# Causal multi-head attention followed by top-two routed gated experts

A Trainium2 kernel in raw Bass, and a series of changes to it. Each change is traced through the code, then its result is given.

The attention part walks 16 batches of four head groups, and every engine runs its own queue over the same token list `ORDER`, built from `SLOT`. For each group the tensor engine writes masked scores into `sa`, the vector engine reduces them to `neg_max`, and a transpose and two DMAs place those values in row `MROW` of `q_stack`. Shifted scores then pass through `st`, `ACT.Exp`, Pool's causal masking of `probs` and the `PV` matmuls into `pv`, and Pool's `ON` scales the transposed result by `r_den` and `wsum`. A later part routes each token to two experts, runs blocks of gathered rows through pipelined `stages`, and adds the weighted results to `x_all`. Within each block, counting semaphores order the engines' queues and the DMAs against one another.

## The inputs

The reference program's inputs, by name, type and shape:

~~~text
L0_attn_x: float32 [16, 512, 128]
L0_attn_W_qkv: float32 [16, 128, 24]
L0_attn_W_out: float32 [16, 8, 128]
L0_ffn_Wr: float32 [128, 8]
L0_ffn_br: float32 [8]
L0_ffn_Wi: float32 [8, 128, 512]
L0_ffn_bi: float32 [8, 512]
L0_ffn_Wg: float32 [8, 128, 512]
L0_ffn_bg: float32 [8, 512]
L0_ffn_Wo: float32 [8, 512, 128]
L0_ffn_bo: float32 [8, 128]
L0_ffn_gamma: float32 [8, 128]
L0_ffn_beta: float32 [8, 128]
~~~

## The kernel

This version passes the check below. Parts that the changes do not touch are left out, as marked.

~~~python
import concourse.bass as bass
from concourse import mybir
from contextlib import ExitStack
def attention_and_routed_experts(nc, x, w_qkv, w_out, wr, br, wi, bi, wg, bg, wo, bo, gamma, beta, out,
                                 BATCHES=16):
    F32, F32R, BF16, I32 = mybir.dt.float32, mybir.dt.float32r, mybir.dt.bfloat16, mybir.dt.int32
    ALU, ACT, AX = mybir.AluOpType, mybir.ActivationFunctionType, mybir.AxisListType
    B, S, D = x.shape
    NH, _, HD3 = w_qkv.shape
    HD = HD3 // 3
    E, _, F = wi.shape
    P = 128
    NT = S // P
    G = 4
    NG = NH // G
    GROUPS_ALL = BATCHES * NG
    R = 32
    TERMS = 3
    C = TERMS + 1
    MROW = TERMS
    SCALE = float(HD) ** -0.5
    LN_EPS, EXPERT_EPS = 1e-5, 1e-12
    MASK = -1e10
    ctx = ExitStack()
    with ctx:
        part = ctx
        def sb(name, shape, dt=F32):
            return part.enter_context(nc.sbuf_tensor(name, shape, dt))
        def pb(name, shape, dt=F32):
            return part.enter_context(nc.psum_tensor(name, shape, dt))
        def sem(name):
            return ctx.enter_context(nc.semaphore(name))
        xn2_d = nc.dram_tensor("xn2_scratch", (BATCHES * S, D), F32).ap()
        q_d = nc.dram_tensor("q_scratch", (NH * HD, C, S), F32).ap()
        k_d = nc.dram_tensor("k_scratch", (NH * HD, C, S), F32).ap()
        max_d = nc.dram_tensor("max_scratch", (2, G, S), F32).ap()
        att_d = nc.dram_tensor("att_scratch", (2, 2, NH, S // HD, 4 * HD), F32).ap()
# ... lines 38 to 62 left out
        k_lo = sb("k_lo", [P, S], F32R)
        q_stack = sb("q_stack", [P, NG, S], F32R)
        k_pad = sb("k_pad", [P, NH, S], F32R)
        v_aug = sb("v_aug", [P, 2, NT, NH, R])
        neg_max = sb("neg_max", [P, 2, G, NT], F32R)
        neg_maxT = sb("neg_maxT", [G * NT, 2, P])
        PT_OFF = [0, 512, 1024, 896]
        PT_COLS = 1280
# ... lines 71 to 77 left out
        mv2 = sb("mv2", [P, NT, 2])
        rstd2 = sb("rstd2", [P, NT])
        nmean2 = sb("nmean2", [P, NT])
        xn2 = sb("xn2", [P, NT, D])
        xn2T = sb("xn2T", [P, S])
        sa = pb("sa", [P, 2, 2, S])
        st = pb("st", [P, 2, S])
        pv = pb("pv", [P, S])
# ... lines 86 to 91 left out
        var1_done, nmean1_done, rstd1_done, ln1_done = (sem("var1_done"), sem("nmean1_done"), sem("rstd1_done"),
                                                        sem("ln1_done"))
        var2_done, nmean2_done, rstd2_done, ln2_done = (sem("var2_done"), sem("nmean2_done"), sem("rstd2_done"),
                                                        sem("ln2_done"))
        misc_written = sem("misc_written")
        xT_done, hi_done, lo_done, vaug_done = sem("xT_done"), sem("hi_done"), sem("lo_done"), sem("vaug_done")
        zT_done, logits_done = sem("zT_done"), sem("logits_done")
        qk_stored = sem("qk_stored")
        stacked = [sem(f"stacked{g}") for g in range(NG)]
        max_stored = sem("max_stored")
        max_landed = [sem(f"max_landed{g}") for g in range(NG)]
        sa_written, sa_read = sem("sa_written"), sem("sa_read")
        maxT_written, maxT_done = sem("maxT_written"), sem("maxT_done")
        st_written, exp_done, masked = sem("st_written"), sem("exp_done"), sem("masked")
        pv_written, pv_read = sem("pv_written"), sem("pv_read")
        rden_done, rscale_done, on_done = sem("rden_done"), sem("rscale_done"), sem("on_done")
        on_stored = [sem(f"on_stored{k}") for k in range(2)]
        att_loaded, x1_done, xn2_stored = sem("att_loaded"), sem("x1_done"), sem("xn2_stored")
        NA, NB_ = 2 * NT, 3 * G
        HEAD_OF = (2, 3, 0, 1)
        SLOT = {
            0: "SR A0 B0 PV0 B1 A1 B2 mT mE A2 B3 PV1 mW AR XL B4 A3 B5 V A4 B6 PV2 B7 A5 B8 PV3 B9 out A6 B10 mR OT RC A7 B11 ON",
            1: "SR A0 B0 PV0 B1 A1 B2 mT mE A2 B3 PV1 mW B4 A3 B5 A4 B6 PV2 B7 ln2 A5 mR B8 PV3 B9 rs2 A6 B10 OT RC A7 B11 zn ON",
            2: "SR A0 B0 PV0 B1 A1 B2 zT mT mE A2 B3 PV1 mW B4 A3 B5 ln A4 B6 PV2 B7 LG A5 mR B8 PV3 B9 rs1 A6 B10 LGa OT RC A7 B11 xn ON",
            3: "SR A0 B0 PV0 B1 A1 B2 xT mT mE A2 B3 PV1 mW B4 A3 B5 Q A4 B6 Ql PV2 B7 A5 mR B8 K PV3 B9 A6 B10 Kl ST OT RC A7 B11 ON",
        }
        AHEAD = {"SR": 4, "A": 3, "mT": 2, "mE": 2, "mW": 2, "mR": 2, "B": 1, "PV": 0, "OT": 0, "RC": 0, "ON": 0}
        BATCH_OF = {"ln": 2, "rs1": 2, "xn": 2, "xT": 2, "Q": 2, "Ql": 2, "K": 2, "Kl": 2, "ST": 2, "V": 1, "XL": 0,
                    "AR": -1, "out": -1, "ln2": -1, "rs2": -1, "zn": -1, "zT": -1, "LG": -1, "LGa": -1}
        FIRST = "ln rs1 xn xT Q Ql K Kl ST SR0 SR1 SR2 SR3 V"
        LAST = "AR out ln2 rs2 zn zT LG LGa"
        def schedule():
            for token in FIRST.split():
                kind = token if token in BATCH_OF else token.rstrip("0123456789")
                yield kind, 0, int(token[len(kind):] or 0)
            for s in range(-3, GROUPS_ALL):
                for token in SLOT[s % NG].split():
                    kind = token if token in BATCH_OF else token.rstrip("0123456789")
                    if kind in AHEAD:
                        n = s + AHEAD[kind]
                        if 0 <= n < GROUPS_ALL and not (kind == "SR" and n < NG):
                            yield kind, int(token[len(kind):] or 0), n
                    else:
                        b = s // NG + BATCH_OF[kind]
                        if 0 <= b < BATCHES:
                            yield kind, 0, b
            for token in LAST.split():
                yield token, 0, BATCHES - 1
        ORDER = list(schedule())
        MISC_USERS = ("xT", "Q", "K", "V", "zT", "LG")
        MISC_ORDER = [(kind, n) for kind, _, n in ORDER if kind in MISC_USERS]
        def misc_use(kind, b):
            return MISC_ORDER.index((kind, b)) + 1
        block = attention.enter_context(nc.Block())
        @block.sync
        def _(sp):
            def load_row(b):
                sp.dma_start(x_row[:, :, :], x[b, :, :].rearrange("(i p) d -> p i d", p=P)).then_inc(x_loaded, 16)
            def stack(b):
                if b > 0:
                    for g in range(NG):
                        sp.wait_ge(stacked[g], 16 * (1 + G) * b)
                for half, (hi, lo, to, hi_rows, lo_row) in enumerate(((q_hi, q_lo, q_d, slice(0, 3, 2), 1),
                                                                      (k_hi, k_lo, k_d, slice(0, 2), 2))):
                    sp.wait_ge(hi_done, 2 * b + half + 1)
                    sp.wait_ge(lo_done, 2 * b + half + 1)
                    sp.dma_start(to[:, hi_rows, :], hi[:, :].bitcast(F32).unsqueeze(1).broadcast_to([P, 2, S]))\
                        .then_inc(qk_stored, 16)
                    sp.dma_start(to[:, lo_row, :], lo[:, :].bitcast(F32)).then_inc(qk_stored, 16)
            def load_group(n):
                b, g = n // NG, n % NG
                sp.wait_ge(qk_stored, 16 * 4 * (b + 1))
                if b > 0:
                    sp.wait_ge(st_written, NB_ * (n - NG + 1))
                sp.dma_start(q_stack[:, g, :].bitcast(F32), q_d.rearrange("m c s -> (m c) s")[P * g:P * g + P, :])\
                    .then_inc(stacked[g], 16)
                for j in range(G):
                    sp.dma_start(k_pad[R * j:R * j + R, G * g + j, :].bitcast(F32),
                                 k_d.rearrange("m c s -> (m c) s")[P * g + R * j:P * g + R * j + R, :])\
                        .then_inc(stacked[g], 16)
# ... lines 172 to 177 left out
            sp.dma_start(wr_sb[:, :], wr).then_inc(w_loaded, 16)
            sp.dma_start(br_bc[:, :], br.rearrange("(a e) -> a e", a=1).broadcast_to([P, E])).then_inc(w_loaded, 16)
            sp.wait_ge(consts, 2)
            for fill, to in ((q_lo, q_d), (k_lo, k_d)):
                sp.dma_start(to[:, MROW, :], fill[:, :].bitcast(F32)).then_inc(rows_filled, 16)
            sp.wait_ge(rows_filled, 32)
            for kind, _, n in ORDER:
# ... lines 185 to 194 left out
                elif kind == "mW":
                    sp.wait_ge(maxT_done, n + 1)
                    if n >= 2:
                        sp.wait_ge(max_landed[(n - 2) % NG], 16 * ((n - 2) // NG + 1))
                    sp.dma_start(max_d[n % 2, :, :].rearrange("j (i q) -> (j i) q", i=NT), neg_maxT[:, n % 2, :])\
                        .then_inc(max_stored, 16)
                elif kind == "mR":
                    sp.wait_ge(max_stored, 16 * (n + 1))
                    sp.dma_start(q_stack[MROW::R, n % NG, :].bitcast(F32), max_d[n % 2, :, :])\
                        .then_inc(max_landed[n % NG], 16)
                elif kind == "ON":
                    b, g = n // NG, n % NG
                    sp.wait_ge(on_done, n + 1)
                    if g == 0 and b >= 2:
                        sp.wait_ge(att_loaded, 16 * 2 * (b - 1))
                    sp.dma_start(att_d[b % 2, :, G * g:G * g + G, :, :]
                                 .rearrange("mm j (r u) f -> (j r) mm (u f)", u=2),
                                 o_n[:, n % 2, :, :, :].rearrange("p mm h m -> p mm (h m)"))\
                        .then_inc(on_stored[n % 2], 16)
                elif kind == "AR":
                    for stored in on_stored:
                        sp.wait_ge(stored, 16 * 2 * (n + 1))
                    if n > 0:
                        sp.wait_ge(x1_done, n)
                    for mm in range(2):
                        sp.dma_start(att[64 * mm:64 * mm + 64, :, :],
                                     att_d[n % 2, mm, :, :, :].rearrange("n p f -> p n f")).then_inc(att_loaded, 16)
                elif kind == "zn":
                    rows = xn2_d.rearrange("(b i p) d -> b p i d", p=P, i=NT)
                    sp.wait_ge(ln2_done, n + 1)
# ... lines 225 to 227 left out
        def _(pool):
            n_ = 0
            def c_(ins):
                nonlocal n_
                n_ += 1
                ins.then_inc(const_a, 1)
                pool.wait_ge(const_a, n_)
# ... lines 235 to 238 left out
            c_(pool.memset(ones_mat[:, :], 1.0))
            c_(pool.tensor_copy(identb[:, :], ident[:, :]))
            c_(pool.memset(maskneg[:, :], 0.0))
            c_(pool.affine_select(out=maskneg[:, :], in_=maskneg[:, :], compare_op=ALU.is_ge, fill=MASK, base=0,
                                  pattern=[[-1, P]], channel_multiplier=1))
            pool.sem_inc(consts, 1)
            pool.wait_ge(consts, 2)
            def inverse_deviation(b, var_done, rstd_done, rs_):
                pool.wait_ge(var_done, b + 1)
                pool.tensor_tensor(rs_[:, :], rs_[:, :], minus_half[:, 0:NT], ALU.pow).then_inc(rstd_done, 1)
            def normalise(b, dst, src, rstd_done, rs_, nm_, ready):
                pool.wait_ge(rstd_done, b + 1)
                for i in range(NT):
                    last = pool.tensor_scalar(dst[:, i, :], src(i), nm_[:, i:i + 1], rs_[:, i:i + 1],
                                              ALU.add, ALU.mult)
                last.then_inc(ready, 1)
            for kind, k, n in ORDER:
                if kind == "rs1":
                    inverse_deviation(n, var1_done, rstd1_done, rstd)
                elif kind == "rs2":
                    inverse_deviation(n, var2_done, rstd2_done, rstd2)
                elif kind == "xn":
                    if n > 0:
                        pool.wait_ge(misc_written, misc_use("xT", n - 1))
                    pool.wait_ge(nmean1_done, n + 1)
                    normalise(n, xn, lambda i: x_row[:, i, :], rstd1_done, rstd, nmean, ln1_done)
                elif kind == "B":
                    third, j = k // G, HEAD_OF[k % G]
                    pool.wait_ge(exp_done, NB_ * n + k + 1)
                    off, w = ((PT_OFF[0], 1), (PT_OFF[1], 1), (PT_OFF[3], 2))[third]
                    blk = probs[:, n % 2, j, off:off + w * P].rearrange("p (a q) -> p a q", q=P)
                    pool.affine_select(out=blk, in_=blk, compare_op=ALU.is_ge, fill=0.0, base=0,
                                       pattern=[[0, w], [1, P]], channel_multiplier=-1).then_inc(masked, 1)
                elif kind == "ON":
                    g = n % NG
                    by_m = o_t[:, :, :].rearrange("p (m u) c -> p u c m", u=2)
                    pool.wait_ge(rden_done, n + 1)
                    pool.tensor_tensor(r_scale[:, :, :], r_den[:, :, :], wsum[:, g, :, :], ALU.mult)\
                        .then_inc(rscale_done, 1)
                    pool.wait_ge(rscale_done, n + 1)
                    if n >= 2:
                        pool.wait_ge(on_stored[n % 2], 16 * (n // 2))
                    pool.tensor_tensor(o_n[:, n % 2, :, :, :], by_m[:, :, 0:HD, :],
                                       r_scale[:, :, :].unsqueeze(2).broadcast_to([P, 2, HD, HD]),
                                       ALU.mult).then_inc(on_done, 1)
                elif kind == "out":
                    pool.wait_ge(x_all_loaded[n % 2], 16 * (n // 2 + 1))
                    pool.wait_ge(att_loaded, 16 * 2 * (n + 1))
                    rows = x_all[:, n * NT:(n + 1) * NT, :].rearrange("p t (n m) -> p t n m", m=HD)
                    pool.tensor_tensor(rows, rows, att[:, :, :].rearrange("p n (t m) -> p t n m", m=HD),
                                       ALU.add).then_inc(x1_done, 1)
                elif kind == "zn":
                    if n > 0:
                        pool.wait_ge(xn2_stored, 16 * n)
                        pool.wait_ge(misc_written, misc_use("zT", n - 1))
                    pool.wait_ge(nmean2_done, n + 1)
                    normalise(n, xn2, lambda i: x_all[:, n * NT + i, :], rstd2_done, rstd2, nmean2, ln2_done)
        @block.tensor
        def _(pe):
            def misc_free(kind, b):
                at = misc_use(kind, b) - 1
                if at:
                    before, b_ = MISC_ORDER[at - 1]
                    done, count = {"xT": (xT_done, b_ + 1), "Q": (lo_done, 2 * b_ + 1), "K": (lo_done, 2 * b_ + 2),
                                   "V": (vaug_done, b_ + 1), "zT": (zT_done, b_ + 1),
                                   "LG": (logits_done, b_ + 1)}[before]
                    pe.wait_ge(done, count)
            def transposes(src):
                for i in range(NT):
                    last = nc.tensor.transpose(misc[:, i * P:(i + 1) * P], src(i), ident[:, :])
                last.then_inc(misc_written, 1)
            def a_step(n, s):
                i, pair, g = NT - 1 - s // 2, s % 2, n % NG
                if s == 0:
                    pe.wait_ge(stacked[g], 16 * (1 + G) * (n // NG + 1))
                if n > 0 or s >= 2:
                    pe.wait_ge(sa_read, NA * n + s - 1)
                width = max(2 * P, P * (i + 1))
                for h in range(2):
                    nc.tensor.matmul(sa[:, s % 2, h, 0:width], q_stack[:, g, i * P:(i + 1) * P],
                                     k_pad[:, G * g + 2 * pair + h, 0:width], start=True, stop=True)
                for h in range(2):
                    last = nc.tensor.matmul(sa[:, s % 2, h, i * P:(i + 1) * P], identb[:, :], maskneg[:, :],
                                            start=False, stop=True, skip_group_check=True)
                last.then_inc(sa_written, 1)
            def b_step(n, t):
                third, j, g = t // G, HEAD_OF[t % G], n % NG
                if t == 0:
                    pe.wait_ge(max_landed[g], 16 * (n // NG + 1))
                if n > 0 or t >= 2:
                    pe.wait_ge(exp_done, NB_ * n + t - 1)
                for kk, at, w in ([(0, 0, 512)], [(1, 0, 384)], [(3, 0, 256), (2, 256, 256)])[third]:
                    last = nc.tensor.matmul(st[:, t % 2, at:at + w], k_pad[:, G * g + j, kk * P:(kk + 1) * P],
                                            q_stack[:, g, S - w:S], start=True, stop=True)
                last.then_inc(st_written, 1)
            def pv_part(n, kk):
                b, g = n // NG, n % NG
                if kk < 3:
                    pe.wait_ge(masked, NB_ * n + G * (kk + 1))
                if kk == 0:
                    pe.wait_ge(vaug_done, b + 1)
                    pe.wait_ge(pv_read, n)
                for j in range(G):
                    w = S - kk * P
                    last = nc.tensor.matmul(pv[R * j:R * j + R, kk * P:S], v_aug[:, b % 2, kk, G * g + j, :],
                                            probs[:, n % 2, j, PT_OFF[kk]:PT_OFF[kk] + w],
                                            start=(kk == 0), stop=True, skip_group_check=True)
                if kk == NT - 1:
                    last.then_inc(pv_written, 1)
            pe.wait_ge(consts, 2)
            pe.wait_ge(w_loaded, 16 * 6)
            nc.tensor.matmul(st[:, 0, 0:D], ones_mat[:, :], wout[:, :], start=True, stop=True).then_inc(wsum_written, 1)
            pe.wait_ge(wsum_done, 1)
            for kind, k, n in ORDER:
# ... lines 353 to 356 left out
                elif kind == "PV":
                    pv_part(n, k)
                elif kind == "mT":
                    pe.wait_ge(sa_read, NA * (n + 1) + (1 if n + 1 < GROUPS_ALL else 0))
                    nc.tensor.transpose(sa[0:G * NT, 0, 1, S - P:S],
                                        neg_max[:, n % 2, :, :].bitcast(F32).rearrange("p j i -> p (j i)"),
                                        ident[:, :]).then_inc(maxT_written, 1)
                elif kind == "xT":
                    misc_free("xT", n)
                    pe.wait_ge(ln1_done, n + 1)
                    transposes(lambda i: xn[:, i, :])
                elif kind in ("Q", "K"):
                    misc_free(kind, n)
                    pe.wait_ge(xT_done, n + 1)
                    nc.tensor.matmul(misc[:, :], (wq if kind == "Q" else wk)[:, :], xnT[:, :],
                                     start=True, stop=True).then_inc(misc_written, 1)
                elif kind == "V":
                    misc_free("V", n)
# ... lines 375 to 389 left out
        def _(act):
            act.wait_ge(consts, 2)
            for kind, k, n in ORDER:
                if kind == "xT":
                    act.wait_ge(misc_written, misc_use("xT", n))
                    if n > 0:
                        act.wait_ge(misc_written, misc_use("V", n - 1))
# ... lines 397 to 403 left out
                elif kind == "V":
                    act.wait_ge(misc_written, misc_use("V", n))
                    if n >= 2:
                        act.wait_ge(pv_written, NG * (n - 1))
                    nc.scalar.activation(v_aug[:, n % 2, :, :, 0:HD],
                                         misc[:, :].rearrange("p (i n h) -> p i n h", i=NT, h=HD),
                                         ACT.Copy).then_inc(vaug_done, 1)
                elif kind == "B":
                    third, j = k // G, HEAD_OF[k % G]
                    if k == 0 and n >= 2:
                        act.wait_ge(pv_written, n - 1)
                    act.wait_ge(st_written, NB_ * n + k + 1)
                    lo, w, at = ((0, 512, 0), (512, 384, 0), (896, 384, 128))[third]
                    nc.scalar.activation(probs[:, n % 2, j, lo:lo + w], st[:, k % 2, at:at + w],
                                         ACT.Exp).then_inc(exp_done, 1)
                elif kind == "zT":
                    act.wait_ge(misc_written, misc_use("zT", n))
                    nc.scalar.activation(xn2T[:, :], misc[:, :], ACT.Copy).then_inc(zT_done, 1)
        @block.vector
        def _(dve):
            V = nc.vector
            chain = 0
            def link(ins):
                nonlocal chain
                chain += 1
                ins.then_inc(stats_chain, 1)
                dve.wait_ge(stats_chain, chain)
            def statistics(src, st_, mv_, rs_, nm_, nmean_done, var_done):
                for i in range(NT):
                    last = V.bn_stats(st_[:, i, :], src(i))
                link(last)
                for i in range(NT):
                    last = V.bn_aggr(mv_[:, i, :], st_[:, i, :])
                link(last)
                V.tensor_scalar(rs_[:, :], mv_[:, :, 1], LN_EPS, None, ALU.add).then_inc(var_done, 1)
                V.tensor_scalar(nm_[:, :], mv_[:, :, 0], -1.0, None, ALU.mult).then_inc(nmean_done, 1)
            V.memset(q_lo[:, :].bitcast(F32), 0.0)
            V.memset(k_lo[:, :].bitcast(F32), 1.0)
            V.memset(k_pad[:, :, :].bitcast(F32), 0.0)
            V.memset(v_aug[:, :, :, :, :], 0.0).then_inc(v_zero, 1)
            dve.wait_ge(v_zero, 1)
# ... lines 445 to 447 left out
            for j in range(G):
                rows = slice(R * j, R * j + R)
                src = st[rows, 0, 0:D].rearrange("p (g j m) -> p g j m", g=NG, j=G)[:, :, j, :]
                for mm in range(2):
                    last = V.tensor_copy(wsum[rows, :, mm, :], src)
            last.then_inc(wsum_done, 1)
            for kind, k, n in ORDER:
                if kind == "ln":
                    dve.wait_ge(x_loaded, 16 * (n + 1))
                    if n > 0:
                        dve.wait_ge(ln1_done, n)
                    statistics(lambda i: x_row[:, i, :], stats, mv, rstd, nmean, nmean1_done, var1_done)
                elif kind in ("Ql", "Kl"):
                    hi, lo, scale = (q_hi, q_lo, SCALE) if kind == "Ql" else (k_hi, k_lo, 1.0)
                    if n == 0:
                        dve.wait_ge(rows_filled, 32)
                    dve.wait_ge(hi_done, 2 * n + (1 if kind == "Ql" else 2))
                    V.scalar_tensor_tensor(lo[:, :], misc[:, :], scale, hi[:, :].bitcast(F32),
                                           ALU.mult, ALU.subtract).then_inc(lo_done, 1)
                elif kind == "A":
                    i, pair = NT - 1 - k // 2, k % 2
                    dve.wait_ge(sa_written, NA * n + k + 1)
                    V.tensor_reduce(neg_max[:, n % 2, 2 * pair:2 * pair + 2, i],
                                    sa[:, k % 2, :, 0:(i + 1) * P], AX.X, ALU.max, negate=True).then_inc(sa_read, 1)
                elif kind == "mE":
                    dve.wait_ge(maxT_written, n + 1)
                    if n + 1 < GROUPS_ALL:
                        dve.wait_ge(sa_written, NA * (n + 1) + 3)
                    if n >= 2:
                        dve.wait_ge(max_stored, 16 * (n - 1))
                    V.tensor_copy(neg_maxT[:, n % 2, :], sa[0:G * NT, 0, 1, S - P:S]).then_inc(maxT_done, 1)
                elif kind == "OT":
                    dve.wait_ge(pv_written, n + 1)
                    if n > 0:
                        dve.wait_ge(on_done, n)
                    V.transpose(o_t[:, :, :].rearrange("p m c -> p (m c)"), pv[:, :]).then_inc(pv_read, 1)
                elif kind == "RC":
                    dve.wait_ge(pv_read, n + 1)
                    if n > 0:
                        dve.wait_ge(rscale_done, n)
                    V.reciprocal(r_den[:, :, :], o_t[:, :, :].rearrange("p (m u) c -> p u c m", u=2)
                                 [:, :, HD, :]).then_inc(rden_done, 1)
                elif kind == "ln2":
                    dve.wait_ge(x1_done, n + 1)
                    if n > 0:
                        dve.wait_ge(ln2_done, n)
                    statistics(lambda i: x_all[:, n * NT + i, :], stats2, mv2, rstd2, nmean2, nmean2_done, var2_done)
                elif kind == "LGa":
                    dve.wait_ge(misc_written, misc_use("LG", n))
                    V.tensor_tensor(logits_all[:, n * NT:(n + 1) * NT, :],
                                    misc[:, 0:NT * E].rearrange("p (i e) -> p i e", i=NT),
                                    br_bc[:, :].unsqueeze(1).broadcast_to([P, NT, E]),
                                    ALU.add).then_inc(logits_done, 1)
        attention.close()
        part = ctx
        logits = logits_all[:, :, :]
        def wait_apart(eng, sem_, value):
            if not isinstance(value, int):
                value = eng.to_reg(value)
                eng.wait_ge(consts, 2)
            eng.wait_ge(sem_, value)
        TT = BATCHES * NT
        NTOK = TT * P
        UNROLL = 8
        BR = 2 * P
        BLOCKS = -(-(TT + E - 1) // UNROLL) * UNROLL
        TILES = 2 * BLOCKS
        FC = F // P
        BIG = 2.0 * E
        OH, NOH = 4, 4
        y2_d = nc.dram_tensor("y2_scratch", (2 * NTOK + TILES * P, D), F32).ap()
# ... lines 519 to 535 left out
        table = sb("table", [P, TILES, 2], I32)
        expert = sb("expert", [P, BLOCKS], I32)
        route = part = ExitStack()
        b_rows = sb("b_rows", [2 * E * FC, P])
# ... lines 540 to 618 left out
        def _(pool):
            n = 0
            def c_(ins):
                nonlocal n
                n += 1
                ins.then_inc(r_const, 1)
                pool.wait_ge(r_const, n)
            def iota(dst, width, step, base_, mult):
                c_(pool.iota(iota_i[:, 0:width], pattern=[[step, width]], base=base_, channel_multiplier=mult))
                c_(pool.tensor_copy(dst, iota_i[:, 0:width]))
# ... lines 629 to 669 left out
            def high_part(k):
                m, e = k // E, k % E
                act.wait_ge(stage_loaded[k % 4], 16 * (k // 4 + 1))
                nc.scalar.activation(w_hi[m][:, e * F:(e + 1) * F], stage[:, k % 4, :],
                                     ACT.Copy).then_inc(w_hi_done, 1)
# ... lines 675 to 685 left out
        def _(pe):
# ... lines 687 to 692 left out
            nc.tensor.matmul(counts_ps[:, 0, :], upper[:, :], rhs, start=True, stop=True)
            nc.tensor.matmul(counts_ps[:, 1, :], onesb[:, :], rhs, start=True, stop=True).then_inc(counts_done, 1)
            pe.wait_ge(table_zero, 1)
            for u in range(NOH):
                nc.tensor.matmul(table_ps[:, :], one_r[:, 0, 0, :], one_v[:, 0, 0, :], start=(u == 0), stop=True,
                                 skip_group_check=True).then_inc(onehot_used, 1)
            with pe.Fori(0, 2 * TT // (NOH * OH)) as t:
                for u in range(NOH):
# ... lines 701 to 706 left out
        def _(dve):
            V = nc.vector
            n = 0
            def link(ins):
                nonlocal n
                n += 1
                ins.then_inc(r_chain, 1)
                dve.wait_ge(r_chain, n)
            def over_e(ap):
                return ap.unsqueeze(2).broadcast_to([P, TT, E])
# ... lines 717 to 796 left out
            link(V.tensor_copy(table[:, :, 1], tab_f[:, 1, :]))
            link(V.tensor_scalar(tab_f[:, 2, :], tab_f[:, 0, :], 0.0, None, ALU.max))
            link(V.tensor_copy(tab_i[:, :], tab_f[:, 2, :]))
            V.tensor_single_scalar(table[:, :, 0], tab_i[:, :], 1, ALU.logical_shift_right).then_inc(table_done, 1)
# ... lines 801 to 803 left out
        NX, NR = 8, 4
        NY = 4
# ... lines 806 to 833 left out
        z_done, x_chain, z_chain = sem("z_done"), sem("x_chain"), sem("z_chain")
        comb_loaded = [sem(f"comb_loaded{u}") for u in range(NY)]
        comb_done, c_chain, out_stored = sem("comb_done"), sem("c_chain"), sem("out_stored")
        experts = ExitStack()
        block = experts.enter_context(nc.Block())
        def rounds(s, u, n):
            return 32 * (s // n + 1) if isinstance(s, int) else (s - u % n) * (32 // n) + 32
        def stages(eng, stage_fns):
            most = max(lag for lag, _ in stage_fns)
            def step(s, u):
                for lag, fn in stage_fns:
                    if isinstance(s, int) and not 0 <= s - lag < BLOCKS:
                        continue
                    fn(s - lag, (u - lag) % UNROLL)
            least = min(lag for lag, _ in stage_fns)
            for u in range(least, UNROLL):
                step(u, u % UNROLL)
            full = BLOCKS // UNROLL - (1 if least < 0 else 0)
            if full > 1:
                with eng.Fori(1, full) as k:
                    for u in range(UNROLL):
                        step(k * UNROLL + u, u)
            for s in range(max(full, 1) * UNROLL, BLOCKS + most):
                step(s, s % UNROLL)
        def expert_registers(eng, name):
            regs = [eng.alloc_register(f"{name}_expert{u}") for u in range(UNROLL)]
            def load(s, u):
                eng.reg_load(regs[u], expert[0:1, bass.ds(s, 1)])
            return load, lambda u: eng.snap(regs[u], min_val=0, max_val=E - 1)
        def before(s, n):
            return isinstance(s, int) and s < n
        @block.gpsimd
        def _(pool):
            def gather(s, u):
                wait_apart(pool, idx_done, s + 1)
                for h in range(2):
                    pool.indirect_dma_start(xg[:, u, h, :], None, xn2_d[0:NTOK, :],
                                            bass.IndirectOffsetOnAxis(from_row[:, u, h:h + 1], 0))\
                        .then_inc(gathered[u], 16)
            def deviation(s, u):
                pool.wait_ge(ve_done, s + 1)
                r = u % NR
                pool.tensor_tensor(inv_dev[:, r, :], inv_dev[:, r, :], minus_half[:, 0:2],
                                   ALU.pow).then_inc(dev_done, 1)
            def scatter(s, u):
                wait_apart(pool, z_done, s + 1)
                for h in range(2):
                    pool.indirect_dma_start(y2_d, bass.IndirectOffsetOnAxis(to_row[:, u % NR, h:h + 1], 0),
                                            z[:, u % NR, h, :], None).then_inc(scattered[u % NR], 16)
            stages(pool, [(2, deviation), (3, scatter), (-4, gather)])
            for r in range(NR):
                pool.wait_ge(scattered[r], 32 * (BLOCKS // NR))
        @block.tensor
        def _(pe):
            load_expert, expert_of = expert_registers(pe, "pe")
            def transpose_x(s, u):
                pe.wait_ge(gathered[u], rounds(s, u, NX))
                if not before(s, 1):
                    pe.wait_ge(xlo_done, s)
                for h in range(2):
                    last = nc.tensor.transpose(xt_ps[:, h * P:(h + 1) * P], xg[:, u, h, :], ident[:, :])
                last.then_inc(xt_written, 1)
            def up_projections(s, u):
# ... lines 897 to 900 left out
                pe.wait_ge(xhi_done, s + 1)
                for bank in range(4):
                    m = bank % 2
                    if not before(s, 1):
                        pe.wait_ge(up_read, 4 * s + (bank - 3))
                    for half in range(2):
                        c = 2 * (bank // 2) + half
# ... lines 908 to 927 left out
            def gamma_beta(s, u):
                e = expert_of(u)
                if not before(s, 1):
                    pe.wait_ge(z_done, s)
                nc.tensor.matmul(gb_ps[:, :], b_sel[:, bass.ds(e * P, P)], b_stack[:, D:3 * D],
                                 start=True, stop=True).then_inc(gb_written, 1)
            stages(pe, [(0, up_projections), (0, load_expert), (1, down), (-2, transpose_x), (2, gamma_beta)])
        @block.scalar
        def _(act):
            load_expert, expert_of = expert_registers(act, "act")
            def copy_weights(s, u):
                e = expert_of(u)
                if not before(s, 2):
                    act.wait_ge(up_written, 4 * s - 4)
                nc.scalar.activation(w_cur[:, u % 2, 0, :], w_hi[0][:, bass.ds(e * F, F)], ACT.Copy)
                nc.scalar.activation(w_cur[:, u % 2, 1, :], w_lo[0][:, bass.ds(e * F, F)],
                                     ACT.Copy).then_inc(wi_copied, 1)
            def activations(s, u):
                if not before(s, 2):
                    act.wait_ge(hid_done, 2 * s - 2)
                for bank in range(4):
                    m = bank % 2
                    act.wait_ge(up_written, 4 * s + (bank + 1))
                    for half in range(2):
                        c = 2 * (bank // 2) + half
# ... lines 953 to 959 left out
            def high_x(s, u):
                act.wait_ge(xt_written, s + 1)
                if not before(s, 2):
                    act.wait_ge(up_written, 4 * s - 4)
                nc.scalar.activation(xt_hi[:, u % 2, :], xt_ps[:, :], ACT.Copy).then_inc(xhi_done, 1)
            stages(act, [(-1, copy_weights), (0, activations), (-2, load_expert), (-2, high_x)])
        @block.vector
        def _(dve):
            V = nc.vector
            load_expert, expert_of = expert_registers(dve, "dve")
            def copy_weights(s, u):
                e = expert_of(u)
                if not before(s, 2):
                    dve.wait_ge(up_read, 4 * s - 4)
                V.tensor_copy(b_cur[:, u % 2, :, :], b_up[:, :, bass.ds(e * FC, FC)])
                V.tensor_copy(w_cur[:, u % 2, 2, :], w_hi[1][:, bass.ds(e * F, F)])
                V.tensor_copy(w_cur[:, u % 2, 3, :], w_lo[1][:, bass.ds(e * F, F)]).then_inc(wg_copied, 1)
            def product(s, u):
                if not before(s, 2):
                    dve.wait_ge(y_written, s - 1)
                for half in range(2):
                    dve.wait_ge(up_read, 4 * s + (2 * half + 2))
                    c = slice(2 * half, 2 * half + 2)
                    V.scalar_tensor_tensor(hid[:, u % 2, c, :], gate[:, u % 2, c, :], 1.0, gelu[:, u % 2, c, :],
                                           ALU.add, ALU.mult).then_inc(hid_done, 1)
            def low_x(s, u):
                dve.wait_ge(xhi_done, s + 1)
                if not before(s, 2):
                    dve.wait_ge(up_written, 4 * s - 4)
                V.tensor_tensor(xt_lo[:, u % 2, :], xt_ps[:, :], xt_hi[:, u % 2, :].bitcast(F32),
                                ALU.subtract).then_inc(xlo_done, 1)
            def take_rows(s, u):
                V.tensor_copy(from_row[:, u, :], table[:, bass.ds(2 * s, 2), 0]).then_inc(idx_done, 1)
            def residual(s, u):
                dve.wait_ge(gathered[u], rounds(s, u, NX))
                dve.wait_ge(y_written, s + 1)
                for h in range(2):
                    last = V.scalar_tensor_tensor(res[:, u % NR, h, :], y_ps[h][:, :], 0.5, xg[:, u, h, :],
                                                  ALU.mult, ALU.add)
                last.then_inc(res_done, 1)
            def statistics(s, u):
                wait_apart(dve, res_done, s + 1)
                for h in range(2):
                    last = V.bn_stats(st6[:, u % 2, h, :], res[:, u % NR, h, :])
                last.then_inc(x_chain, 1)
            def mean_and_variance(s, u):
                wait_apart(dve, x_chain, 2 * s + 1)
                for h in range(2):
                    last = V.bn_aggr(mean_var[:, u % NR, h, :], st6[:, u % 2, h, :])
                last.then_inc(x_chain, 1)
            def add_epsilon(s, u):
                dve.wait_ge(x_chain, 2 * s + 2)
                V.tensor_scalar(inv_dev[:, u % NR, :], mean_var[:, u % NR, :, 1], EXPERT_EPS, None, ALU.add)\
                    .then_inc(ve_done, 1)
            def scale(s, u):
                r = u % NR
                if not before(s, NR):
                    dve.wait_ge(scattered[r], rounds(s, u, NR) - 32)
                V.tensor_copy(to_row[:, r, :], table[:, bass.ds(2 * s, 2), 1])
                dve.wait_ge(gb_written, s + 1)
                for h in range(2):
                    last = V.scalar_tensor_tensor(z[:, r, h, :], res[:, r, h, :], mean_var[:, r, h, 0:1],
                                                  gb_ps[:, 0:D], ALU.subtract, ALU.mult)
                last.then_inc(z_chain, 1)
            def shift(s, u):
                r = u % NR
                dve.wait_ge(z_chain, s + 1)
                dve.wait_ge(dev_done, s + 1)
                for h in range(2):
                    last = V.scalar_tensor_tensor(z[:, r, h, :], z[:, r, h, :], inv_dev[:, r, h:h + 1],
                                                  gb_ps[:, D:2 * D], ALU.mult, ALU.add)
                last.then_inc(z_done, 1)
# ... lines 1032 to 1036 left out
        GROUPS = TT // NT
        @block2.sync
        def _(sp):
            y2_v = y2_d[0:2 * NTOK, :].rearrange("(g i p c) d -> g p i (c d)", p=P, i=NT, c=2)
            for g in range(GROUPS):
                if g >= NY:
                    sp.wait_ge(comb_done, g - NY + 1)
                sp.dma_start(y2[:, g % NY, :, :], y2_v[g, :, :, :]).then_inc(comb_loaded[g % NY], 16)
        @block2.scalar
        def _(act):
            out_v = out.rearrange("b (p t) d -> b p t d", t=NT)
            for g in range(GROUPS):
                act.wait_ge(comb_done, g + 1)
                act.dma_start(out_v[g, :, :, :], x_all[:, g * NT:(g + 1) * NT, :]).then_inc(out_stored, 16)
            act.wait_ge(out_stored, 16 * GROUPS)
        @block2.vector
        def _(dve):
            for g in range(GROUPS):
                dve.wait_ge(comb_loaded[g % NY], 16 * (g // NY + 1))
                for c in range(2):
                    for t in range(g * NT, (g + 1) * NT):
                        last = nc.vector.scalar_tensor_tensor(
                            x_all[:, t, :], y2[:, g % NY, t % NT, c * D:(c + 1) * D], weight[:, t, c:c + 1],
                            x_all[:, t, :], ALU.mult, ALU.add)
                    if c == 0:
                        last.then_inc(c_chain, 1)
                        dve.wait_ge(c_chain, g + 1)
                last.then_inc(comb_done, 1)
_INS = ["L0_attn_x", "L0_attn_W_qkv", "L0_attn_W_out", "L0_ffn_Wr", "L0_ffn_br", "L0_ffn_Wi", "L0_ffn_bi",
        "L0_ffn_Wg", "L0_ffn_bg", "L0_ffn_Wo", "L0_ffn_bo", "L0_ffn_gamma", "L0_ffn_beta"]
def kernel(**inputs):
# ... lines 1068 to 1073 left out
    for name in _INS:
        a = _np.ascontiguousarray(inputs[name])
        arrays[name] = a
        args.append(nc.dram_tensor(name, a.shape, _mybir.dt.from_np(a.dtype), kind="ExternalInput").ap())
    shape = arrays["L0_attn_x"].shape
    out = nc.dram_tensor("out", shape, _mybir.dt.float32, kind="ExternalOutput").ap()
# ... lines 1080 to 1083 left out
~~~

## The check

Each version is built for the chip and then run in the instruction-level simulator with its race detector on. The run must end, and the outputs must be finite and agree with the reference within bounds. A version can fail by a data race (a PSUM bank conflict among them), a semaphore race, a deadlock, NaN or inf, wrong values, a read of memory that it has not written, or a refusal by the build. The simulator fills memory that was never written with NaN and refuses most reads of bytes that still belong to an earlier tile.

## Change 1, to the kernel above

~~~diff
--- before.py
+++ after.py
@@ -107,13 +107,14 @@
         rden_done, rscale_done, on_done = sem("rden_done"), sem("rscale_done"), sem("on_done")
         on_stored = [sem(f"on_stored{k}") for k in range(2)]
         att_loaded, x1_done, xn2_stored = sem("att_loaded"), sem("x1_done"), sem("xn2_stored")
-        NA, NB_ = 2 * NT, 3 * G
+        A_STEPS = ((3, (0, 1)), (3, (2, 3)), (2, (0, 1)), (2, (2, 3)), (1, (0, 1, 2, 3)), (0, (0, 1, 2, 3)))
+        NA, NB_ = len(A_STEPS), 3 * G
         HEAD_OF = (2, 3, 0, 1)
         SLOT = {
-            0: "SR A0 B0 PV0 B1 A1 B2 mT mE A2 B3 PV1 mW AR XL B4 A3 B5 V A4 B6 PV2 B7 A5 B8 PV3 B9 out A6 B10 mR OT RC A7 B11 ON",
-            1: "SR A0 B0 PV0 B1 A1 B2 mT mE A2 B3 PV1 mW B4 A3 B5 A4 B6 PV2 B7 ln2 A5 mR B8 PV3 B9 rs2 A6 B10 OT RC A7 B11 zn ON",
-            2: "SR A0 B0 PV0 B1 A1 B2 zT mT mE A2 B3 PV1 mW B4 A3 B5 ln A4 B6 PV2 B7 LG A5 mR B8 PV3 B9 rs1 A6 B10 LGa OT RC A7 B11 xn ON",
-            3: "SR A0 B0 PV0 B1 A1 B2 xT mT mE A2 B3 PV1 mW B4 A3 B5 Q A4 B6 Ql PV2 B7 A5 mR B8 K PV3 B9 A6 B10 Kl ST OT RC A7 B11 ON",
+            0: "SR A0 B0 PV0 B1 A1 B2 mT mE A2 B3 PV1 mW AR XL B4 A3 B5 V B6 A4 B7 PV2 B8 out A5 B9 PV3 B10 mR OT RC B11 ON",
+            1: "SR A0 B0 PV0 B1 A1 B2 mT mE A2 B3 PV1 mW B4 A3 B5 B6 A4 B7 PV2 ln2 B8 mR A5 B9 PV3 rs2 B10 OT RC B11 zn ON",
+            2: "SR A0 B0 PV0 B1 A1 B2 zT mT mE A2 B3 PV1 mW B4 A3 B5 ln B6 A4 B7 PV2 LG B8 mR A5 B9 PV3 rs1 B10 LGa OT RC B11 xn ON",
+            3: "SR A0 B0 PV0 B1 A1 B2 xT mT mE A2 B3 PV1 mW B4 A3 B5 Q B6 A4 Ql B7 PV2 B8 mR A5 B9 K PV3 B10 Kl ST OT RC B11 ON",
         }
         AHEAD = {"SR": 4, "A": 3, "mT": 2, "mE": 2, "mW": 2, "mR": 2, "B": 1, "PV": 0, "OT": 0, "RC": 0, "ON": 0}
         BATCH_OF = {"ln": 2, "rs1": 2, "xn": 2, "xT": 2, "Q": 2, "Ql": 2, "K": 2, "Kl": 2, "ST": 2, "V": 1, "XL": 0,
@@ -465,10 +466,11 @@
                     V.scalar_tensor_tensor(lo[:, :], misc[:, :], scale, hi[:, :].bitcast(F32),
                                            ALU.mult, ALU.subtract).then_inc(lo_done, 1)
                 elif kind == "A":
-                    i, pair = NT - 1 - k // 2, k % 2
+                    i, heads = A_STEPS[k]
                     dve.wait_ge(sa_written, NA * n + k + 1)
-                    V.tensor_reduce(neg_max[:, n % 2, 2 * pair:2 * pair + 2, i],
-                                    sa[:, k % 2, :, 0:(i + 1) * P], AX.X, ALU.max, negate=True).then_inc(sa_read, 1)
+                    scores = sa[:, k % 2, :, :].rearrange("p b (e k) -> p (b e) k", e=len(heads) // 2)
+                    V.tensor_reduce(neg_max[:, n % 2, heads[0]:heads[-1] + 1, i], scores[:, :, 0:(i + 1) * P],
+                                    AX.X, ALU.max, negate=True).then_inc(sa_read, 1)
                 elif kind == "mE":
                     dve.wait_ge(maxT_written, n + 1)
                     if n + 1 < GROUPS_ALL:
~~~

The per-group row-max work is cut from eight steps to six by `A_STEPS`, with `SLOT` and the `A` branch of the vector engine rewritten for it, while `a_step` keeps its own indexing. Two things are to be checked: whether what `a_step` leaves in `sa` at the last two steps gives `neg_max` usable shifts for its heads, and whether the `sa_written` and `sa_read` counts still agree across engines.

At `s = 4` and `s = 5`, `a_step` computes `i = 1` with `pair` 0 and 1, writing two heads into columns 0:256 of two banks. Columns 256:512 keep what steps 0 to 3 wrote, since the Trainium skill, "PSUM — Partial Sum Buffer", says a starting matmul clears bits, not data; `mT` left finite maxima in one block. Each half counts as a head, and each row of it holds an unmasked score, because a diagonal's first column is never masked. So `neg_max` is finite and score-sized; it reaches all keys of a query equally through row `MROW`, and `r_den` divides it out. Scaled eight-wide products of normalised rows keep `ACT.Exp` in range.

`NA` is 6, and each `SLOT` string lists `A0` to `A5`, adding one to `sa_written` and `sa_read` per step. `NA * n + s - 1` reads cover step `s - 2`, the half's previous user. `mE` waits for `A2`'s write, 6(n + 1) + 3; that `A2`'s own wait asks for `A0`'s read, not for `A1`'s.

Verdict: it passes the check.

Result: the version passed the check.

## Change 2, on top of change 1

~~~diff
--- before.py
+++ after.py
@@ -111,10 +111,10 @@
         NA, NB_ = len(A_STEPS), 3 * G
         HEAD_OF = (2, 3, 0, 1)
         SLOT = {
-            0: "SR A0 B0 PV0 B1 A1 B2 mT mE A2 B3 PV1 mW AR XL B4 A3 B5 V B6 A4 B7 PV2 B8 out A5 B9 PV3 B10 mR OT RC B11 ON",
-            1: "SR A0 B0 PV0 B1 A1 B2 mT mE A2 B3 PV1 mW B4 A3 B5 B6 A4 B7 PV2 ln2 B8 mR A5 B9 PV3 rs2 B10 OT RC B11 zn ON",
-            2: "SR A0 B0 PV0 B1 A1 B2 zT mT mE A2 B3 PV1 mW B4 A3 B5 ln B6 A4 B7 PV2 LG B8 mR A5 B9 PV3 rs1 B10 LGa OT RC B11 xn ON",
-            3: "SR A0 B0 PV0 B1 A1 B2 xT mT mE A2 B3 PV1 mW B4 A3 B5 Q B6 A4 Ql B7 PV2 B8 mR A5 B9 K PV3 B10 Kl ST OT RC B11 ON",
+            0: "SR A0 B0 B1 PV0 B2 A1 B3 mT mE A2 B4 mW AR XL B5 A3 B6 V B7 A4 B8 out B9 PV1 PV2 PV3 mR B10 A5 B11 OT RC ON",
+            1: "SR A0 B0 B1 PV0 B2 A1 B3 mT mE A2 B4 mW B5 A3 B6 B7 A4 ln2 B8 B9 PV1 PV2 PV3 mR rs2 B10 A5 B11 OT RC zn ON",
+            2: "SR A0 B0 B1 PV0 B2 A1 B3 mT mE A2 zT B4 mW B5 A3 ln B6 B7 A4 LG B8 B9 PV1 PV2 PV3 mR rs1 B10 A5 LGa B11 OT RC xn ON",
+            3: "SR A0 B0 B1 PV0 B2 A1 B3 mT mE A2 xT B4 mW B5 A3 Q B6 B7 A4 Ql B8 B9 PV1 PV2 PV3 K mR B10 A5 Kl ST B11 OT RC ON",
         }
         AHEAD = {"SR": 4, "A": 3, "mT": 2, "mE": 2, "mW": 2, "mR": 2, "B": 1, "PV": 0, "OT": 0, "RC": 0, "ON": 0}
         BATCH_OF = {"ln": 2, "rs1": 2, "xn": 2, "xT": 2, "Q": 2, "Ql": 2, "K": 2, "Kl": 2, "ST": 2, "V": 1, "XL": 0,
@@ -254,10 +254,8 @@
                                               ALU.add, ALU.mult)
                 last.then_inc(ready, 1)
             for kind, k, n in ORDER:
-                if kind == "rs1":
+                if kind == "ln":
                     inverse_deviation(n, var1_done, rstd1_done, rstd)
-                elif kind == "rs2":
-                    inverse_deviation(n, var2_done, rstd2_done, rstd2)
                 elif kind == "xn":
                     if n > 0:
                         pool.wait_ge(misc_written, misc_use("xT", n - 1))
@@ -288,6 +286,7 @@
                     rows = x_all[:, n * NT:(n + 1) * NT, :].rearrange("p t (n m) -> p t n m", m=HD)
                     pool.tensor_tensor(rows, rows, att[:, :, :].rearrange("p n (t m) -> p t n m", m=HD),
                                        ALU.add).then_inc(x1_done, 1)
+                    inverse_deviation(n, var2_done, rstd2_done, rstd2)
                 elif kind == "zn":
                     if n > 0:
                         pool.wait_ge(xn2_stored, 16 * n)
@@ -309,17 +308,21 @@
                     last = nc.tensor.transpose(misc[:, i * P:(i + 1) * P], src(i), ident[:, :])
                 last.then_inc(misc_written, 1)
             def a_step(n, s):
-                i, pair, g = NT - 1 - s // 2, s % 2, n % NG
+                (i, heads), g = A_STEPS[s], n % NG
                 if s == 0:
                     pe.wait_ge(stacked[g], 16 * (1 + G) * (n // NG + 1))
                 if n > 0 or s >= 2:
                     pe.wait_ge(sa_read, NA * n + s - 1)
                 width = max(2 * P, P * (i + 1))
-                for h in range(2):
-                    nc.tensor.matmul(sa[:, s % 2, h, 0:width], q_stack[:, g, i * P:(i + 1) * P],
-                                     k_pad[:, G * g + 2 * pair + h, 0:width], start=True, stop=True)
-                for h in range(2):
-                    last = nc.tensor.matmul(sa[:, s % 2, h, i * P:(i + 1) * P], identb[:, :], maskneg[:, :],
+                each = len(heads) // 2
+                for h, j in enumerate(heads):
+                    at = (h % each) * 2 * P
+                    nc.tensor.matmul(sa[:, s % 2, h // each, at:at + width], q_stack[:, g, i * P:(i + 1) * P],
+                                     k_pad[:, G * g + j, 0:width], start=True, stop=True)
+                for bank in range(2):
+                    diagonal = sa[:, s % 2, bank, :].rearrange("p (e k) -> p e k", e=each)[:, :, i * P:(i + 1) * P]
+                    last = nc.tensor.matmul(diagonal, identb[:, :],
+                                            maskneg[:, :].unsqueeze(1).broadcast_to([P, each, P]),
                                             start=False, stop=True, skip_group_check=True)
                 last.then_inc(sa_written, 1)
             def b_step(n, t):
@@ -848,14 +851,7 @@
                         continue
                     fn(s - lag, (u - lag) % UNROLL)
             least = min(lag for lag, _ in stage_fns)
-            for u in range(least, UNROLL):
-                step(u, u % UNROLL)
-            full = BLOCKS // UNROLL - (1 if least < 0 else 0)
-            if full > 1:
-                with eng.Fori(1, full) as k:
-                    for u in range(UNROLL):
-                        step(k * UNROLL + u, u)
-            for s in range(max(full, 1) * UNROLL, BLOCKS + most):
+            for s in range(least, BLOCKS + most):
                 step(s, s % UNROLL)
         def expert_registers(eng, name):
             regs = [eng.alloc_register(f"{name}_expert{u}") for u in range(UNROLL)]
~~~

This packs four heads into the last two `a_step` steps, reorders `SLOT`, moves both `inverse_deviation` calls earlier in the Pool queue and fully unrolls `stages`. Two things are to be checked: whether the vector engine can reach `ln2` without Pool work queued behind the `var2_done` wait, and whether the scores left in `sa` after the `diagonal` matmuls give `neg_max` a safe shift for every head.

In slot s, Pool passes `B0` to `B8` of group s + 1, raises `x1_done`, and waits for `var2_done`, raised at the next slot's `ln2`. Behind stand `B9` to `B11` and `ON` of group s. Before `ln2` the vector engine runs `A5`, `OT` and `RC`, which ask for `ON` of group s - 1, then `A0` to `A4`. Towards `A4` the tensor engine's one wait on group s + 1's masks is `PV0`, at 12(s + 1) + 4, which `B3` meets; `PV1` stands after `ln2`. `ON` holds the sync queue, but slot s's `SR` and `mR` precede it. In `SLOT[2]` the `var1_done` wait at `ln` is met by statistics that follow `A3`, again past `PV0` and no later `PV` token. The unrolled `stages` makes the same steps in the same order, with integer arguments.

At steps 4 and 5 two `start=True` matmuls share each bank, and the second clears the first's written-bits. The `start=False` mask adds onto the second head's diagonal and overwrites the first's with 0 or -1e10. The second head keeps its maximum; the first gets the larger of 0 and its tile-0 scores, or 0 at `i = 0`. Both are finite, `r_den` divides them out, and scaled scores stay in `ACT.Exp`'s range.

Verdict: it passes the check.

Result: the version passed the check.

## Change 3, on top of change 1

~~~diff
--- before.py
+++ after.py
@@ -309,17 +309,21 @@
                     last = nc.tensor.transpose(misc[:, i * P:(i + 1) * P], src(i), ident[:, :])
                 last.then_inc(misc_written, 1)
             def a_step(n, s):
-                i, pair, g = NT - 1 - s // 2, s % 2, n % NG
+                (i, heads), g = A_STEPS[s], n % NG
                 if s == 0:
                     pe.wait_ge(stacked[g], 16 * (1 + G) * (n // NG + 1))
                 if n > 0 or s >= 2:
                     pe.wait_ge(sa_read, NA * n + s - 1)
                 width = max(2 * P, P * (i + 1))
-                for h in range(2):
-                    nc.tensor.matmul(sa[:, s % 2, h, 0:width], q_stack[:, g, i * P:(i + 1) * P],
-                                     k_pad[:, G * g + 2 * pair + h, 0:width], start=True, stop=True)
-                for h in range(2):
-                    last = nc.tensor.matmul(sa[:, s % 2, h, i * P:(i + 1) * P], identb[:, :], maskneg[:, :],
+                each = len(heads) // 2
+                for h, j in enumerate(heads):
+                    at = (h % each) * 2 * P
+                    nc.tensor.matmul(sa[:, s % 2, h // each, at:at + width], q_stack[:, g, i * P:(i + 1) * P],
+                                     k_pad[:, G * g + j, 0:width], start=True, stop=True)
+                for bank in range(2):
+                    diagonal = sa[:, s % 2, bank, :].rearrange("p (e k) -> p e k", e=each)[:, :, i * P:(i + 1) * P]
+                    last = nc.tensor.matmul(diagonal, identb[:, :],
+                                            maskneg[:, :].unsqueeze(1).broadcast_to([P, each, P]),
                                             start=False, stop=True, skip_group_check=True)
                 last.then_inc(sa_written, 1)
             def b_step(n, t):
~~~

This makes `a_step` follow `A_STEPS`, placing two heads in each `sa` bank at the last two steps and masking each bank with one `diagonal` matmul. Two things are to be checked: whether the written-bits after two `start=True` matmuls in one bank let the mask leave `neg_max` a safe shift, and whether the `diagonal` columns match those that the vector engine's `scores` view reads.

At steps 4 and 5, `each` is 2, and every `sa` bank takes two 256-column matmuls with `start=True`. The Trainium skill, "PSUM — Partial Sum Buffer", states that this clears the written-bits of the whole bank, not the data, and that a matmul without it adds where a bit is set and overwrites where it is clear. So after the second, 0:256 is clear: the mask adds to the second head's diagonal and replaces the first's by 0 or -1e10. The second head gets its true maximum; the first the larger of 0 and its tile-0 scores, or 0 at `i = 0`. Each shift is finite and `r_den` divides it out; scaled scores fit `ACT.Exp`.

`diagonal` covers columns 128:256 and 384:512 at `i = 1`, 0:128 and 256:384 at `i = 0`. `scores` splits the bank by the same `e` and reads 0:256, or 0:128, of each half, so it takes in both blocks. Head h is at bank `h // each`, half `h % each`: place h of `(b e)`.

Verdict: it passes the check.

Result: the version passed the check.

## Change 4, on top of change 2

~~~diff
--- before.py
+++ after.py
@@ -254,8 +254,10 @@
                                               ALU.add, ALU.mult)
                 last.then_inc(ready, 1)
             for kind, k, n in ORDER:
-                if kind == "ln":
+                if kind == "rs1":
                     inverse_deviation(n, var1_done, rstd1_done, rstd)
+                elif kind == "rs2":
+                    inverse_deviation(n, var2_done, rstd2_done, rstd2)
                 elif kind == "xn":
                     if n > 0:
                         pool.wait_ge(misc_written, misc_use("xT", n - 1))
@@ -286,7 +288,6 @@
                     rows = x_all[:, n * NT:(n + 1) * NT, :].rearrange("p t (n m) -> p t n m", m=HD)
                     pool.tensor_tensor(rows, rows, att[:, :, :].rearrange("p n (t m) -> p t n m", m=HD),
                                        ALU.add).then_inc(x1_done, 1)
-                    inverse_deviation(n, var2_done, rstd2_done, rstd2)
                 elif kind == "zn":
                     if n > 0:
                         pool.wait_ge(xn2_stored, 16 * n)
~~~

This returns the two `inverse_deviation` calls of the Pool queue from `ln` and `out` to the tokens `rs1` and `rs2`. Two things are to be checked: whether `rs1` and `rs2` fall between the statistics and `xn` or `zn` in `SLOT`, `FIRST` and `LAST`, and whether the `var1_done` and `var2_done` waits there hold back no Pool work that the vector engine needs first.

`rs1` stands after `ln` and before `xn` in slot 2 and in `FIRST`; `rs2` stands after `ln2` and before `zn` in slot 1 and in `LAST`. At `ln` the vector engine's `statistics` writes the variance plus epsilon into `rstd` and raises `var1_done` to n + 1; Pool's `rs1` waits for that count, applies `ALU.pow` and raises `rstd1_done`, for which `normalise` at `xn` waits. `rstd2` takes the same route from `ln2` through `rs2` to `zn`. The next batch's `statistics` waits for `ln1_done` or `ln2_done` at n + 1, so it rewrites neither vector early.

The vector engine reaches `ln2` after `A4`, and its wait needs `x1_done`, raised at `out` one slot earlier; `ln` follows `A3` and waits for `x_loaded` and the previous batch's `ln1_done`. Of the slot's `PV` tokens the tensor engine passes `PV0` alone before those steps, and its `masked` count 12s + 4 concerns masks that Pool made in slot s - 1. Behind `rs1` or `rs2` Pool holds `B10`, `B11`, `xn` or `zn`, and `ON` of that slot, none of which these steps ask for.

Verdict: it passes the check.

Result: the version passed the check.
